# Rework of the final MLP: output-layer weight layout, the PSUM half its result lands in, and the schedule of the closing runs

A Trainium2 kernel in raw Bass, reviewed for correctness before it was run.

## The reference

~~~python
import numpy as np
import jax
import jax.numpy as jnp
def _softmax(x, axis=-1):
    return jax.nn.softmax(x, axis=axis)
def _gelu(x):
    return jax.nn.gelu(x, approximate=True)
def _silu(x):
    return jax.nn.silu(x)
def _sigmoid(x):
    return jax.nn.sigmoid(x)
def _layernorm(x, axis=-1, eps=1e-05):
    m = jnp.mean(x, axis=axis, keepdims=True)
    v = jnp.var(x, axis=axis, keepdims=True)
    return (x - m) / jnp.sqrt(v + eps)
def _scatter_add(tgt, idx, src, axis=0):
    return tgt.at[idx].add(src)
def _segment_sum(src, seg, n):
    return jax.ops.segment_sum(src, seg, n)
kernel_name = 'mk_dlrm_tower_d1_rec_r8_22454a'
def setup_inputs(seed: int=0):
    np.random.seed(seed)
    _w = jnp.asarray
    def _rec_inputs():
        import jax
        import jax.numpy as jnp
        _tk = jax.random.key(seed)
        dense_ctx = jax.random.normal(jax.random.fold_in(_tk, 190), (1024, 16), jnp.float32)
        ids = jnp.stack([jax.random.randint(jax.random.fold_in(_tk, 200 + f), (1024,), 0, v, jnp.int32) for f, v in enumerate([12500, 125000, 12500, 12500, 1000, 1250, 1250, 1250, 125000, 1250, 1250, 1250, 1000, 1000, 12500, 1000, 1000, 125000, 1000, 1000, 12500, 12500, 1250, 1250, 1000, 12500, 125000, 12500, 12500, 1000, 1000, 125000])], axis=1)
        tbl_0 = 0.05 * jax.random.normal(jax.random.fold_in(_tk, 500 + 0), (12500, 16), jnp.float32)
        tbl_1 = 0.05 * jax.random.normal(jax.random.fold_in(_tk, 500 + 1), (125000, 16), jnp.float32)
        tbl_2 = 0.05 * jax.random.normal(jax.random.fold_in(_tk, 500 + 2), (12500, 16), jnp.float32)
        tbl_3 = 0.05 * jax.random.normal(jax.random.fold_in(_tk, 500 + 3), (12500, 16), jnp.float32)
        tbl_4 = 0.05 * jax.random.normal(jax.random.fold_in(_tk, 500 + 4), (1000, 16), jnp.float32)
        tbl_5 = 0.05 * jax.random.normal(jax.random.fold_in(_tk, 500 + 5), (1250, 16), jnp.float32)
        tbl_6 = 0.05 * jax.random.normal(jax.random.fold_in(_tk, 500 + 6), (1250, 16), jnp.float32)
        tbl_7 = 0.05 * jax.random.normal(jax.random.fold_in(_tk, 500 + 7), (1250, 16), jnp.float32)
        tbl_8 = 0.05 * jax.random.normal(jax.random.fold_in(_tk, 500 + 8), (125000, 16), jnp.float32)
        tbl_9 = 0.05 * jax.random.normal(jax.random.fold_in(_tk, 500 + 9), (1250, 16), jnp.float32)
        tbl_10 = 0.05 * jax.random.normal(jax.random.fold_in(_tk, 500 + 10), (1250, 16), jnp.float32)
        tbl_11 = 0.05 * jax.random.normal(jax.random.fold_in(_tk, 500 + 11), (1250, 16), jnp.float32)
        tbl_12 = 0.05 * jax.random.normal(jax.random.fold_in(_tk, 500 + 12), (1000, 16), jnp.float32)
        tbl_13 = 0.05 * jax.random.normal(jax.random.fold_in(_tk, 500 + 13), (1000, 16), jnp.float32)
        tbl_14 = 0.05 * jax.random.normal(jax.random.fold_in(_tk, 500 + 14), (12500, 16), jnp.float32)
        tbl_15 = 0.05 * jax.random.normal(jax.random.fold_in(_tk, 500 + 15), (1000, 16), jnp.float32)
        tbl_16 = 0.05 * jax.random.normal(jax.random.fold_in(_tk, 500 + 16), (1000, 16), jnp.float32)
        tbl_17 = 0.05 * jax.random.normal(jax.random.fold_in(_tk, 500 + 17), (125000, 16), jnp.float32)
        tbl_18 = 0.05 * jax.random.normal(jax.random.fold_in(_tk, 500 + 18), (1000, 16), jnp.float32)
        tbl_19 = 0.05 * jax.random.normal(jax.random.fold_in(_tk, 500 + 19), (1000, 16), jnp.float32)
        tbl_20 = 0.05 * jax.random.normal(jax.random.fold_in(_tk, 500 + 20), (12500, 16), jnp.float32)
        tbl_21 = 0.05 * jax.random.normal(jax.random.fold_in(_tk, 500 + 21), (12500, 16), jnp.float32)
        tbl_22 = 0.05 * jax.random.normal(jax.random.fold_in(_tk, 500 + 22), (1250, 16), jnp.float32)
        tbl_23 = 0.05 * jax.random.normal(jax.random.fold_in(_tk, 500 + 23), (1250, 16), jnp.float32)
        tbl_24 = 0.05 * jax.random.normal(jax.random.fold_in(_tk, 500 + 24), (1000, 16), jnp.float32)
        tbl_25 = 0.05 * jax.random.normal(jax.random.fold_in(_tk, 500 + 25), (12500, 16), jnp.float32)
        tbl_26 = 0.05 * jax.random.normal(jax.random.fold_in(_tk, 500 + 26), (125000, 16), jnp.float32)
        tbl_27 = 0.05 * jax.random.normal(jax.random.fold_in(_tk, 500 + 27), (12500, 16), jnp.float32)
        tbl_28 = 0.05 * jax.random.normal(jax.random.fold_in(_tk, 500 + 28), (12500, 16), jnp.float32)
        tbl_29 = 0.05 * jax.random.normal(jax.random.fold_in(_tk, 500 + 29), (1000, 16), jnp.float32)
        tbl_30 = 0.05 * jax.random.normal(jax.random.fold_in(_tk, 500 + 30), (1000, 16), jnp.float32)
        tbl_31 = 0.05 * jax.random.normal(jax.random.fold_in(_tk, 500 + 31), (125000, 16), jnp.float32)
        _rk = jax.random.fold_in(_tk, 7)
        W_top1 = 0.0693375 * jax.random.normal(jax.random.fold_in(_tk, 801), (208, 512), jnp.float32)
        W_top2 = 0.0441942 * jax.random.normal(jax.random.fold_in(_tk, 802), (512, 256), jnp.float32)
        W_top3 = 0.0625 * jax.random.normal(jax.random.fold_in(_tk, 803), (256, 1), jnp.float32)
        b_top1 = jnp.zeros((512,), jnp.float32)
        b_top2 = jnp.zeros((256,), jnp.float32)
        return (dense_ctx, ids, tbl_0, tbl_1, tbl_2, tbl_3, tbl_4, tbl_5, tbl_6, tbl_7, tbl_8, tbl_9, tbl_10, tbl_11, tbl_12, tbl_13, tbl_14, tbl_15, tbl_16, tbl_17, tbl_18, tbl_19, tbl_20, tbl_21, tbl_22, tbl_23, tbl_24, tbl_25, tbl_26, tbl_27, tbl_28, tbl_29, tbl_30, tbl_31, W_top1, b_top1, W_top2, b_top2, W_top3)
    dense_ctx, ids, tbl_0, tbl_1, tbl_2, tbl_3, tbl_4, tbl_5, tbl_6, tbl_7, tbl_8, tbl_9, tbl_10, tbl_11, tbl_12, tbl_13, tbl_14, tbl_15, tbl_16, tbl_17, tbl_18, tbl_19, tbl_20, tbl_21, tbl_22, tbl_23, tbl_24, tbl_25, tbl_26, tbl_27, tbl_28, tbl_29, tbl_30, tbl_31, W_top1, b_top1, W_top2, b_top2, W_top3 = _rec_inputs()
    def _L0_rec_setup():
        import jax, jax.numpy as jnp
        import numpy as np
        B, M, D = (2048, 32, 16)
        LAYERS = [64, 64, 64]
        key = jax.random.key(seed)
        ks = jax.random.split(key, 4)
        inp = {'embeddings': jax.random.normal(ks[0], (B, M, D), dtype=jnp.float32)}
        hk_1 = M
        for i, hk in enumerate(LAYERS):
            scale = (2.0 / (M * hk_1 + hk)) ** 0.5
            inp[f'W{i}'] = jax.random.normal(ks[i + 1], (M, hk_1, hk), dtype=jnp.float32) * scale
            hk_1 = hk
        return inp
    _L0_rec_all = _L0_rec_setup()
    _L0_rec_in = {k: v for k, v in _L0_rec_all.items() if k in ('W0', 'W1', 'W2')}
    del _L0_rec_all
    return {'dense_ctx': dense_ctx, 'ids': ids, 'tbl_0': tbl_0, 'tbl_1': tbl_1, 'tbl_2': tbl_2, 'tbl_3': tbl_3, 'tbl_4': tbl_4, 'tbl_5': tbl_5, 'tbl_6': tbl_6, 'tbl_7': tbl_7, 'tbl_8': tbl_8, 'tbl_9': tbl_9, 'tbl_10': tbl_10, 'tbl_11': tbl_11, 'tbl_12': tbl_12, 'tbl_13': tbl_13, 'tbl_14': tbl_14, 'tbl_15': tbl_15, 'tbl_16': tbl_16, 'tbl_17': tbl_17, 'tbl_18': tbl_18, 'tbl_19': tbl_19, 'tbl_20': tbl_20, 'tbl_21': tbl_21, 'tbl_22': tbl_22, 'tbl_23': tbl_23, 'tbl_24': tbl_24, 'tbl_25': tbl_25, 'tbl_26': tbl_26, 'tbl_27': tbl_27, 'tbl_28': tbl_28, 'tbl_29': tbl_29, 'tbl_30': tbl_30, 'tbl_31': tbl_31, 'W_top1': W_top1, 'b_top1': b_top1, 'W_top2': W_top2, 'b_top2': b_top2, 'W_top3': W_top3, 'L0_rec_W0': _L0_rec_in['W0'], 'L0_rec_W1': _L0_rec_in['W1'], 'L0_rec_W2': _L0_rec_in['W2']}
def reference(dense_ctx, ids, tbl_0, tbl_1, tbl_2, tbl_3, tbl_4, tbl_5, tbl_6, tbl_7, tbl_8, tbl_9, tbl_10, tbl_11, tbl_12, tbl_13, tbl_14, tbl_15, tbl_16, tbl_17, tbl_18, tbl_19, tbl_20, tbl_21, tbl_22, tbl_23, tbl_24, tbl_25, tbl_26, tbl_27, tbl_28, tbl_29, tbl_30, tbl_31, W_top1, b_top1, W_top2, b_top2, W_top3, L0_rec_W0, L0_rec_W1, L0_rec_W2):
    import jax
    import jax.numpy as jnp
    def _L0_rec_ref(embeddings, W0, W1, W2):
        import jax, jax.numpy as jnp
        import numpy as np
        B, M, D = (2048, 32, 16)
        LAYERS = [64, 64, 64]
        x0 = embeddings
        xk = x0
        outs = []
        for W in (W0, W1, W2):
            xk = jax.nn.relu(jnp.einsum('bmd,bhd,mhk->bkd', x0, xk, W))
            outs.append(jnp.sum(xk, axis=2))
        return jnp.concatenate(outs, axis=1)
    e = jnp.stack([tbl_0[ids[:, 0]], tbl_1[ids[:, 1]], tbl_2[ids[:, 2]], tbl_3[ids[:, 3]], tbl_4[ids[:, 4]], tbl_5[ids[:, 5]], tbl_6[ids[:, 6]], tbl_7[ids[:, 7]], tbl_8[ids[:, 8]], tbl_9[ids[:, 9]], tbl_10[ids[:, 10]], tbl_11[ids[:, 11]], tbl_12[ids[:, 12]], tbl_13[ids[:, 13]], tbl_14[ids[:, 14]], tbl_15[ids[:, 15]], tbl_16[ids[:, 16]], tbl_17[ids[:, 17]], tbl_18[ids[:, 18]], tbl_19[ids[:, 19]], tbl_20[ids[:, 20]], tbl_21[ids[:, 21]], tbl_22[ids[:, 22]], tbl_23[ids[:, 23]], tbl_24[ids[:, 24]], tbl_25[ids[:, 25]], tbl_26[ids[:, 26]], tbl_27[ids[:, 27]], tbl_28[ids[:, 28]], tbl_29[ids[:, 29]], tbl_30[ids[:, 30]], tbl_31[ids[:, 31]]], axis=1)
    z = _L0_rec_ref(e, L0_rec_W0, L0_rec_W1, L0_rec_W2)
    z = z.reshape(z.shape[0], -1)
    h = jnp.concatenate([z, dense_ctx], axis=1)
    h = jnp.maximum(h @ W_top1 + b_top1, 0.0)
    h = jnp.maximum(h @ W_top2 + b_top2, 0.0)
    y = h @ W_top3
    return y
_drawn_inputs = setup_inputs
def setup_inputs(seed=0):
    import zlib
    import numpy as np
    out = dict(_drawn_inputs(seed))
    spreads = {'b_top1': (0.0, 2.0), 'b_top2': (0.0, 0.8)}
    factors = {'tbl_0': 8.0,
     'tbl_1': 8.0,
     'tbl_2': 8.0,
     'tbl_3': 8.0,
     'tbl_4': 8.0,
     'tbl_5': 8.0,
     'tbl_6': 8.0,
     'tbl_7': 8.0,
     'tbl_8': 8.0,
     'tbl_9': 8.0,
     'tbl_10': 8.0,
     'tbl_11': 8.0,
     'tbl_12': 8.0,
     'tbl_13': 8.0,
     'tbl_14': 8.0,
     'tbl_15': 8.0,
     'tbl_16': 8.0,
     'tbl_17': 8.0,
     'tbl_18': 8.0,
     'tbl_19': 8.0,
     'tbl_20': 8.0,
     'tbl_21': 8.0,
     'tbl_22': 8.0,
     'tbl_23': 8.0,
     'tbl_24': 8.0,
     'tbl_25': 8.0,
     'tbl_26': 8.0,
     'tbl_27': 8.0,
     'tbl_28': 8.0,
     'tbl_29': 8.0,
     'tbl_30': 8.0,
     'tbl_31': 8.0,
     'L0_rec_W0': 3.465,
     'L0_rec_W1': 8.0,
     'L0_rec_W2': 8.0,
     'dense_ctx': 7.3}
    for name, (base, spread) in spreads.items():
        noise = np.random.default_rng([zlib.crc32(name.encode()), seed]).standard_normal(out[name].shape)
        drawn = base * np.exp(spread * noise) if base else spread * noise
        out[name] = jnp.asarray(drawn.astype(out[name].dtype))
    for name, factor in factors.items():
        out[name] = (out[name] * factor).astype(out[name].dtype)
    return out
~~~

## The kernel before

This version passed the check below.

~~~python
from contextlib import ExitStack
import concourse.bass as bass
from concourse import mybir
F32 = mybir.dt.float32
I32 = mybir.dt.int32
ALU = mybir.AluOpType
ACT = mybir.ActivationFunctionType
AX_X = mybir.AxisListType.X
P = 128
BATCH = 1024
FIELDS = 32
DIM = 16
HK = 64
LAYERS = 3
THREADS = 2
ROWS = 32
COLS = ROWS * DIM
UNITS = BATCH // (THREADS * ROWS)
TILES = BATCH // P
STEPS = FIELDS // 2
B_GATHER = P // FIELDS
GATHERS = ROWS // B_GATHER
Q = P // FIELDS
Q_APART = STEPS // 2
KEPT = 2 * FIELDS + Q_APART
BLOCK = 4
BLOCKS = STEPS // BLOCK
FIRST_STEP = {1: 0, 2: 2 * BLOCK}
DOUBLES = STEPS // 2
AHEAD = 2
SUM_TILES = 4
L0_STEPS = SUM_TILES + 1
DVE_RING = 10
WARM_UP = 16
UNIT_SLOTS = 2 * STEPS + L0_STEPS
DELTA = 18
L2_SLOT = STEPS + L0_STEPS
LEAD = 5
SPLIT_BEGIN, SPLIT_PACE, SPLIT_L2 = DELTA - 15.5, 0.66, DELTA - 4
H1, H2 = 512, 256
REST = HK + DIM
MLP_CHUNKS = ((0, 512), (512, 384), (896, 128))
MLP_PARTS = [(layer, j) for layer, width in ((1, H1), (2, H2)) for j in range(width // HK)] + [(3, 0)]
MLP_STEPS = {1: 2, 2: H1 // P, 3: H2 // P}
MLP_LOADS = 16 * 6
def begin(c, j):
    return DELTA * c + UNIT_SLOTS * j
def split(c, j, layer):
    return (c, j) == (0, 0) and layer < 2
def sum_slot(c, j):
    if j < 0:
        return (-6, SPLIT_BEGIN + 4)[c]
    return begin(c, j) + (4 if j > 0 else (20, 10)[c])
def l0_slot(c, j):
    if j < 0:
        return (-L0_STEPS, SPLIT_L2 - 1.1)[c]
    return begin(c, j) + (26 if (c, j) == (0, 0) else STEPS)
def evac0_slot(c, j):
    if j < 0:
        return (-0.2, begin(1, 0) - 0.2)[c]
    return begin(c, j) + (32 if (c, j) == (0, 0) else 29)
def step_slot(c, j, layer, i):
    at = begin(c, j)
    if split(c, j, layer):
        return at + SPLIT_BEGIN + SPLIT_PACE * i
    if (c, j, layer) == (0, 0, 2):
        return at + SPLIT_L2 + i + (L0_STEPS if i >= 10 else 0)
    return at + (layer - 1) * L2_SLOT + i
def pool_doubles(c, j, layer):
    if j == 0 and layer == 1:
        return ()
    if j + AHEAD >= UNITS:
        return {1: (3, 6), 2: (3, 7)}[layer]
    return {1: (6,), 2: ((3, 7), (5,))[c]}[layer]
def by_pool(c, j, layer, i):
    return i // 2 in pool_doubles(c, j, layer)
def dve_positions(c, j, layer):
    return [i for i in range(STEPS) if not by_pool(c, j, layer, i)]
def dve_before(c, j, layer, i=0):
    whole = sum(len(dve_positions(c, n, l)) for n in range(j) for l in (1, 2))
    if layer == 2:
        whole += len(dve_positions(c, j, 1))
    return whole + sum(n < i for n in dve_positions(c, j, layer))
def pool_before(c, j, layer, i=0):
    whole = sum(len(pool_doubles(c, n, l)) for n in range(j) for l in (1, 2))
    if layer == 2:
        whole += len(pool_doubles(c, j, 1))
    return whole + sum(2 * d < i for d in pool_doubles(c, j, layer))
def dve_groups(c, j, layer):
    return [(i, 2) for i in range(0, STEPS, 2) if not by_pool(c, j, layer, i)]
def mlp_plan():
    first = [begin(c, UNITS - 1) + STEPS for c in range(THREADS)]
    last = [begin(c, UNITS) for c in range(THREADS)]
    layer1, layer2 = range(H1 // HK), range(H1 // HK, (H1 + H2) // HK)
    end = len(MLP_PARTS) - 1
    runs = [(0, first[0], [(0, i) for i in layer1[0:2]]),
            (1, first[1], [(0, i) for i in layer1[2:4]]),
            (0, last[0], [(0, i) for i in layer1[4:8]] + [(0, i) for i in layer2[0:2]]),
            (0, last[1], [(0, layer2[2])] + [(1, i) for i in layer1[0::2]] + [(2, i) for i in layer1[0::2]]
             + [(1, i) for i in layer2[0::2]] + [(0, end)] + [(2, i) for i in layer2[0::2]] + [(1, end), (2, end)]),
            (1, last[1], [(0, layer2[3])] + [(1, i) for i in layer1[1::2]] + [(2, i) for i in layer1[1::2]]
             + [(1, i) for i in layer2[1::2]] + [(2, i) for i in layer2[1::2]])]
    plan = []
    for half, at, parts in runs:
        for n, i in parts:
            steps = MLP_STEPS[MLP_PARTS[i][0]]
            one = MLP_CHUNKS[n][1] / COLS
            plan.append((at, one, half, n, i))
            at += steps * one
    return sorted(plan)
def mlp_done_order():
    ends = [(at + one * (MLP_STEPS[MLP_PARTS[i][0]] - 1), at, n, i, half) for at, one, half, n, i in mlp_plan()]
    return [(end + 1.2, n, i, half) for end, at, n, i, half in sorted(ends)]
def in_order(works):
    return [work[1:] for work in sorted(works, key=lambda work: work[0])]
def units():
    return [(c, j) for j in range(UNITS) for c in range(THREADS)]
def pe_order():
    works = []
    for c, j in [(c, -1) for c in range(THREADS)] + units():
        at = begin(c, j)
        if j >= 0:
            works += [(step_slot(c, j, layer, i), "step", c, j, layer, i) for layer in (1, 2) for i in range(STEPS)]
        if j + 1 < UNITS:
            works.append((sum_slot(c, j) + 0.5, "sums", c, j + 1, 0, 0))
            works += [(l0_slot(c, j) + i, "layer0", c, j + 1, 0, i) for i in range(L0_STEPS)]
    for number, (at, one, half, n, i) in enumerate(mlp_plan()):
        works += [(at + one * k, "mlp", number, half, n, i, k) for k in range(MLP_STEPS[MLP_PARTS[i][0]])]
    return in_order(works)
def z_slot(layer, tile):
    j = 2 * tile + 1
    return {0: evac0_slot(1, j - 1) + 4, 1: begin(1, j) + STEPS + 5, 2: begin(1, j + 1) + 2}[layer]
def act_order():
    works = []
    for c, j in [(c, -1) for c in range(THREADS)] + units():
        at = begin(c, j)
        if j >= 0:
            works.append((SPLIT_L2 - 1.1 if (c, j) == (0, 0) else at + STEPS, "finish", 1, c, j))
            works.append((at + UNIT_SLOTS, "finish", 2, c, j))
        if j + 1 < UNITS:
            works.append((sum_slot(c, j) + 1.5, "squares", 0, c, j + 1))
            works.append((evac0_slot(c, j), "finish", 0, c, j + 1))
    works += [(z_slot(layer, tile) + 1, "place", layer, tile, 0) for layer in range(LAYERS) for tile in range(TILES)]
    works += [(at, "mlp", half, n, i) for at, n, i, half in mlp_done_order()]
    return in_order(works)
def dve_order():
    works = []
    for c, j in units():
        at = begin(c, j)
        works += [(step_slot(c, j, 1, i) - LEAD, "product", c, j, 1, i, width) for i, width in dve_groups(c, j, 1)]
        earliest = SPLIT_L2 - 2 if (c, j) == (0, 0) else at + STEPS + 2.5
        works += [(max(step_slot(c, j, 2, i) - LEAD, earliest + i / 100), "product", c, j, 2, i, width)
                  for i, width in dve_groups(c, j, 2)]
    works += [(z_slot(layer, tile), "sum", layer, tile, 0, 0, 0) for layer in range(LAYERS) for tile in range(TILES)]
    return in_order(works)
def pool_order():
    works = []
    for c, j in units():
        at = begin(c, j)
        works += [(at + 2 * d - 5, "product", c, j, 1, d) for d in pool_doubles(c, j, 1)]
        works += [(max(step_slot(c, j, 2, 2 * d) - 5, SPLIT_L2 + 1 if (c, j) == (0, 0) else at + 20), "product", c, j, 2, d)
                  for d in pool_doubles(c, j, 2)]
        if j + AHEAD < UNITS:
            first, pace = ((SPLIT_L2 + 2, 1.6), (SPLIT_L2 + 14, 1.9))[c] if j == 0 else (at - 3, 3.7)
            works += [(first + pace * e, "gather", c, j + AHEAD, 0, e) for e in range(GATHERS)]
    return in_order(works)
def sp_order():
    works = []
    for c, j in units():
        at = begin(c, j)
        if j + 1 < UNITS:
            works.append((at + 22, "block", c, j + 1, 2))
            works.append((at + 26, "block", c, j + 1, 3))
        if j + 2 < UNITS:
            works.append((at + 28, "stage", c, j + 2, 0))
            works.append((at + 30, "block", c, j + 2, 0))
            works.append((at + 34, "block", c, j + 2, 1))
    works.append((begin(0, UNITS - 1) + 1, "mlp", 0, 0, 0))
    return in_order(works)
def cin_tower(nc, dense_ctx, ids, base, table, w_top1, b_top1, w_top2, b_top2, w_top3,
              w0_ab, w0_ba, w0_diag, in_pair, of_field, w1, w2, ident, out):
    with ExitStack() as ctx:
        def sb(name, shape, dt=F32):
            return ctx.enter_context(nc.sbuf_tensor(name, shape, dt))
        def psum(name, shape):
            return ctx.enter_context(nc.psum_tensor(name, shape, F32))
        def sem(name):
            return ctx.enter_context(nc.semaphore(name))
        def sems(name):
            return [sem(f"{name}{c}") for c in range(THREADS)]
        x0_rows = nc.dram_tensor("x0_rows", (THREADS * UNITS * KEPT, COLS), F32, kind="Internal").ap()
        x0_wide = sb("x0_wide", [P, THREADS, 6, BLOCK * COLS])
        dve_ring = sb("dve_ring", [P, THREADS, DVE_RING, COLS])
        pool_ring = sb("pool_ring", [P, THREADS, 2, COLS])
        gathered = sb("gathered", [P, THREADS, 2, GATHERS * DIM])
        pair_squares = sb("pair_squares", [P, THREADS, SUM_TILES, COLS])
        own_squares = sb("own_squares", [P, THREADS, COLS])
        x_sb = sb("x_sb", [P, 2, THREADS, COLS])
        layer_out = sb("layer_out", [P, LAYERS, 2, COLS])
        z_half = sb("z_half", [P, LAYERS, 2, ROWS])
        features = sb("features", [P, 2, BATCH])
        w0_sb = sb("w0_sb", [P, SUM_TILES, HK])
        w0d_sb = sb("w0d_sb", [P, HK])
        in_pair_sb = sb("in_pair_sb", [P, P])
        w_sb = [sb(f"w_sb{l}", [P, STEPS, HK]) for l in (1, 2)]
        ident_sb = sb("ident_sb", [P, P])
        idx = sb("idx", [P, THREADS * UNITS, GATHERS], I32)
        base_sb = sb("base_sb", [P, GATHERS], I32)
        acc = [psum(f"acc{i}", [P, COLS]) for i in range(2)]
        sums_ps = psum("sums_ps", [P, 2, COLS])
        x_ps = psum("x_ps", [P, 4, COLS])
        BANK = {(2, 0): 0, (1, 1): 1, (2, 1): 2, (1, 0): 3}
        w0b_sb = pool_ring[:, 0, 0, 0:SUM_TILES * HK].rearrange("p (t k) -> p t k", k=HK)
        of_field_sb = pool_ring[:, 0, 1, :].rearrange("p (t n) -> p t n", n=P)
        dense = pool_ring[:, 1, 0, 0:TILES * DIM].rearrange("p (t f) -> p t f", f=DIM)
        free0 = x0_wide[:, 0, 0:2, :].rearrange("p a n -> p (a n)")
        taken = [0]
        def mlp(n, rows=P):
            taken[0] += n
            return free0[0:rows, taken[0] - n:taken[0]]
        wt1 = mlp(2 * H1).rearrange("p (c j) -> p c j", c=2)
        wt2 = mlp(H1 // P * H2).rearrange("p (c j) -> p c j", j=H2)
        wt3 = mlp(H2 // P)
        b1 = mlp(H1 // HK)
        b2 = mlp(H2 // HK)
        y_sb = mlp(BATCH, 1)
        h1 = x0_wide[:, 1, 0:2, :].rearrange("p a (c n) -> p (a c) n", n=BATCH)
        h2 = pair_squares[:, 0].rearrange("p (c s) n -> p c (s n)", c=H2 // P)
        mlp_banks = [sums_ps[:, 0, :], sums_ps[:, 1, :], x_ps[:, BANK[1, 0], :], x_ps[:, BANK[2, 0], :]]
        mlp_starts = [(n, i) for _, _, _, n, i in mlp_plan()]
        mlp_ends = [(n, i) for _, n, i, _ in mlp_done_order()]
        def mlp_bank(n, i):
            return mlp_banks[mlp_starts.index((n, i)) % len(mlp_banks)]
        def mlp_count(n, i):
            return mlp_ends.index((n, i)) + 1
        weights = sem("weights")
        weights_b = sem("weights_b")
        step_weights = sem("step_weights")
        w0_added = sem("w0_added")
        w0_halved = sem("w0_halved")
        w0_summed = sem("w0_summed")
        idx_loaded = sem("idx_loaded")
        idx_made = sem("idx_made")
        rows_gathered = [sems(f"rows_gathered{h}_") for h in range(2)]
        x0_staged = sems("x0_staged")
        near_loaded = sems("near_loaded")
        x0_loaded = [sems(f"x0_loaded{i}_") for i in range(6)]
        sums_made = sem("sums_made")
        squares_made = sem("squares_made")
        dve_made = sems("dve_made")
        dve_used = sems("dve_used")
        pool_made = sems("pool_made")
        pool_used = sems("pool_used")
        layer0_done = sems("layer0_done")
        x_ps_made = {l: sems(f"x_ps_made{l}_") for l in (1, 2)}
        x_sb_made = {l: sems(f"x_sb_made{l}_") for l in (1, 2)}
        out_made = [sems(f"out_made{l}_") for l in range(LAYERS)]
        z_half_made = [sem(f"z_half_made{l}") for l in range(LAYERS)]
        z_made = [sem(f"z_made{l}") for l in range(LAYERS)]
        dense_loaded = sem("dense_loaded")
        mlp_loaded = sem("mlp_loaded")
        dense_turned = sem("dense_turned")
        dense_made = sem("dense_made")
        mlp_done = sem("mlp_done")
        hidden_made = sem("hidden_made")
        y_written = sem("y_written")
        def block_slot(j, block):
            return 2 * (j % 2) + block if block < 2 else 2 + block
        def block_loads(j, block):
            return 16 * (j + 1 if block >= 2 else j // 2 + 1)
        def wait_block(eng, c, j, block):
            eng.wait_ge(x0_loaded[block_slot(j, block)][c], block_loads(j, block))
        def wait_first_step(eng, c, j):
            eng.wait_ge(near_loaded[c], 16 * (j + 1))
        def wait_layer(eng, layer, c, j):
            if layer == 0:
                eng.wait_ge(layer0_done[c], j + 1)
            elif by_pool(c, j, layer, STEPS - 1):
                eng.wait_ge(pool_used[c], pool_before(c, j, layer, STEPS))
            else:
                eng.wait_ge(dve_used[c], dve_before(c, j, layer, STEPS))
        def step_at(layer, i):
            return (FIRST_STEP[layer] + i) % STEPS
        def x0_step(c, j, layer, i, width=1):
            t = step_at(layer, i)
            return x0_wide[:, c, block_slot(j, t // BLOCK), (t % BLOCK) * COLS:(t % BLOCK + width) * COLS]
        def sum_number(c, j):
            return THREADS * j + c
        def sum_banks(c, j):
            if (c, j) == (1, 0):
                return BANK[1, 1]
            return BANK[2, 0] if c == 0 and j != 1 else BANK[2, 1]
        def out_half(c):
            return slice(c * HK, (c + 1) * HK)
        def made_in(c, j, layer):
            if split(c, j, layer):
                first, second = slice(0, COLS // 2), slice(COLS // 2, COLS)
                return [(first, acc[0][out_half(0), first]), (second, acc[1][out_half(1), second])]
            return [(slice(0, COLS), acc[j % 2][out_half(c), :])]
        block = ctx.enter_context(nc.Block())
        @block.sync
        def _(sp):
            def rows_of(c, j):
                return x0_rows[(THREADS * j + c) * KEPT:(THREADS * j + c + 1) * KEPT, :]
            def stage(c, j):
                sp.wait_ge(rows_gathered[j % 2][c], 16 * GATHERS * (j // 2 + 1))
                rows, wide = rows_of(c, j), GATHERS * DIM
                sp.dma_start(bass.AP(rows.tensor, rows.offset, [[wide, P], [FIELDS * COLS, 2], [1, wide]]),
                             gathered[:, c, j % 2, :].unsqueeze(1).broadcast_to([P, 2, wide])).then_inc(x0_staged[c], 16)
                again = Q_APART * B_GATHER
                sp.dma_start(bass.AP(rows.tensor, rows.offset + 2 * FIELDS * COLS, [[wide, again], [1, wide]]),
                             gathered[0:again, c, j % 2, :]).then_inc(x0_staged[c], 16)
            def load_steps(c, j, t, n, done):
                rows = rows_of(c, j)
                src = bass.AP(rows.tensor, rows.offset + t * COLS,
                              [[COLS, FIELDS], [Q_APART * COLS, Q], [1, n * COLS]])
                sp.dma_start(x0_step(c, j, 1, t, n), src).then_inc(done, 16)
            def load_first_step(c, j):
                load_steps(c, j, 0, 1, near_loaded[c])
            def load_block(c, j, blk):
                first = 1 if blk == 0 else 0
                load_steps(c, j, blk * BLOCK + first, BLOCK - first, x0_loaded[block_slot(j, blk)][c])
            def block_read(c, j, blk):
                last = (BLOCK * blk - FIRST_STEP[2]) % STEPS + BLOCK
                sp.wait_ge(dve_made[c], dve_before(c, j, 2, last))
                if pool_before(c, j, 2, last):
                    sp.wait_ge(pool_made[c], pool_before(c, j, 2, last))
            sp.dma_start(idx[:], ids).then_inc(idx_loaded, 16)
            sp.dma_start(base_sb[:], base).then_inc(idx_loaded, 16)
            sp.dma_start(dense, dense_ctx.rearrange("(t p) f -> p t f", p=P)).then_inc(dense_loaded, 16)
            sp.dma_start(ident_sb[:], ident).then_inc(weights, 16)
            sp.dma_start(w0_sb[:], w0_ab).then_inc(weights_b, 16)
            sp.dma_start(w0b_sb, w0_ba).then_inc(weights_b, 16)
            sp.dma_start(of_field_sb, of_field).then_inc(weights, 16)
            sp.dma_start(w0d_sb[:], w0_diag).then_inc(weights, 16)
            sp.dma_start(in_pair_sb[:], in_pair).then_inc(weights, 16)
            sp.dma_start(w_sb[0][:], w1).then_inc(step_weights, 16)
            sp.dma_start(w_sb[1][:], w2).then_inc(step_weights, 16)
            stage(0, 0)
            sp.wait_ge(x0_staged[0], 32)
            load_first_step(0, 0)
            load_block(0, 0, 0)
            load_block(0, 0, 1)
            stage(1, 0)
            load_block(0, 0, 2)
            sp.wait_ge(x0_staged[1], 32)
            load_first_step(1, 0)
            load_block(0, 0, 3)
            load_block(1, 0, 0)
            load_block(1, 0, 1)
            stage(0, 1)
            load_block(1, 0, 2)
            sp.wait_ge(x0_staged[0], 64)
            load_first_step(0, 1)
            load_block(1, 0, 3)
            load_block(0, 1, 0)
            load_block(0, 1, 1)
            stage(1, 1)
            sp.wait_ge(x0_staged[1], 64)
            load_first_step(1, 1)
            load_block(1, 1, 0)
            load_block(1, 1, 1)
            for work, c, j, blk in in_order_of_sp:
                if work == "stage":
                    stage(c, j)
                elif work == "block":
                    if blk < 2:
                        block_read(c, j - 2, blk)
                        if blk == 0:
                            sp.wait_ge(x0_staged[c], 32 * (j + 1))
                            load_first_step(c, j)
                    else:
                        block_read(c, j - 1, blk)
                    load_block(c, j, blk)
                else:
                    block_read(0, UNITS - 2, 1)
                    sp.dma_start(wt1[:, 0, :], w_top1[0:P, :]).then_inc(mlp_loaded, 16)
                    sp.dma_start(wt1[0:REST, 1, :], w_top1[P:, :]).then_inc(mlp_loaded, 16)
                    sp.dma_start(wt2, w_top2.rearrange("(c p) j -> p c j", p=P)).then_inc(mlp_loaded, 16)
                    sp.dma_start(wt3, w_top3).then_inc(mlp_loaded, 16)
                    sp.dma_start(b1, b_top1).then_inc(mlp_loaded, 16)
                    sp.dma_start(b2, b_top2).then_inc(mlp_loaded, 16)
            for n, (first, rows) in enumerate(MLP_CHUNKS):
                sp.wait_ge(hidden_made, mlp_count(n, len(MLP_PARTS) - 1))
                sp.dma_start(out[first:first + rows, :].rearrange("n a -> a n"),
                             y_sb[:, first:first + rows]).then_inc(y_written, 16)
            sp.wait_ge(y_written, 16 * len(MLP_CHUNKS))
        @block.gpsimd
        def _(pool):
            def gather(c, j, e):
                if e == 0 and j >= 2:
                    pool.wait_ge(x0_staged[c], 32 * (j - 1))
                unit = THREADS * j + c
                pool.indirect_dma_start(
                    gathered[:, c, j % 2, e * DIM:(e + 1) * DIM], None, table,
                    bass.IndirectOffsetOnAxis(ap=idx[:, unit, e:e + 1], axis=0)).then_inc(rows_gathered[j % 2][c], 16)
            def product(c, j, layer, d):
                if d == pool_doubles(c, j, layer)[0]:
                    pool.wait_ge(x_sb_made[layer][c], 2 * (j + 1))
                if layer == 1:
                    wait_block(pool, c, j, 2 * d // BLOCK)
                n = pool_before(c, j, layer, 2 * d)
                if n:
                    pool.wait_ge(pool_used[c], n)
                nc.gpsimd.tensor_tensor(
                    pool_ring[:, c], x0_step(c, j, layer, 2 * d, 2).rearrange("p (s n) -> p s n", n=COLS),
                    x_sb[:, layer - 1, c, :].unsqueeze(1).broadcast_to([P, 2, COLS]),
                    ALU.mult).then_inc(pool_made[c], 1)
            pool.wait_ge(idx_loaded, 32)
            nc.gpsimd.tensor_tensor(idx[:, 0, :], idx[:, 0, :], base_sb[:], ALU.add).then_inc(idx_made, 1)
            pool.wait_ge(idx_made, 1)
            for e in range(GATHERS):
                gather(0, 0, e)
            rest = base_sb[:].unsqueeze(1).broadcast_to([P, THREADS * UNITS - 1, GATHERS])
            nc.gpsimd.tensor_tensor(idx[:, 1:, :], idx[:, 1:, :], rest, ALU.add).then_inc(idx_made, 1)
            pool.wait_ge(idx_made, 2)
            for c, j in ((1, 0), (0, 1), (1, 1)):
                for e in range(GATHERS):
                    gather(c, j, e)
            pool.wait_ge(w0_summed, 1)
            for work, c, j, layer, i in in_order_of_pool:
                if work == "gather":
                    gather(c, j, i)
                else:
                    product(c, j, layer, i)
        @block.scalar
        def _(act):
            def squares(c, j):
                n = sum_number(c, j)
                act.wait_ge(sums_made, 4 * (n + 1))
                bank = sum_banks(c, j)
                nc.scalar.activation(pair_squares[:, c, 0:2, :], x_ps[:, bank:bank + 2, :],
                                     ACT.Square).then_inc(squares_made, 1)
                nc.scalar.activation(pair_squares[:, c, 2:4, :], sums_ps[:], ACT.Square).then_inc(squares_made, 1)
                wait_first_step(act, c, j)
                nc.scalar.activation(own_squares[:, c, :], x0_step(c, j, 1, 0), ACT.Square,
                                     scale=Q ** -0.5).then_inc(squares_made, 1)
            def finish(layer, c, j):
                h, tile = j % 2, j // 2
                wait_layer(act, layer, c, j)
                if layer == 0 and c == 0 and j > 0:
                    act.wait_ge(squares_made, 3 * sum_number(1, j) + 1)
                if layer == 0 and c == 1 and 0 < j < UNITS - 1:
                    act.wait_ge(squares_made, 3 * sum_number(0, j + 1) + 1)
                if layer == 1 and j < UNITS - 1 and (c, j) != (0, 0):
                    act.wait_ge(squares_made, 3 * sum_number(c, j + 1) + 1)
                if layer < 2:
                    for half in range(2):
                        for cols, part in made_in(c, j, layer):
                            done = nc.scalar.activation(x_ps[out_half(half), BANK[layer + 1, c], cols], part, ACT.Relu)
                        done.then_inc(x_ps_made[layer + 1][c], 1)
                if tile > 0:
                    act.wait_ge(z_half_made[layer], tile)
                for cols, part in made_in(c, j, layer):
                    done = nc.scalar.activation(layer_out[out_half(c), layer, h, cols], part, ACT.Relu)
                done.then_inc(out_made[layer][c], 1)
                if layer < 2:
                    act.wait_ge(out_made[layer][c], j + 1)
                    for half in range(2):
                        nc.scalar.copy(x_sb[out_half(half), layer, c, :],
                                       layer_out[out_half(c), layer, h, :]).then_inc(x_sb_made[layer + 1][c], 1)
            def place(layer, tile):
                act.wait_ge(z_half_made[layer], tile + 1)
                rows = slice(HK, P) if layer == 1 else slice(0, HK)
                to = features[rows, layer // 2, tile * P:(tile + 1) * P].rearrange("k (h c r) -> k h c r", h=2, c=2)
                for c in range(THREADS):
                    nc.scalar.copy(to[:, :, c, :], z_half[out_half(c), layer, :, :]).then_inc(z_made[layer], 1)
            def hidden(half, n, i):
                (layer, j), (first, rows) = MLP_PARTS[i], MLP_CHUNKS[n]
                act.wait_ge(mlp_done, mlp_count(n, i))
                bank = mlp_bank(n, i)
                if layer == 3:
                    nc.scalar.copy(y_sb[:, first:first + rows], bank[0:1, 0:rows]).then_inc(hidden_made, 1)
                else:
                    bias, dst = ((b1, h1), (b2, h2))[layer - 1]
                    nc.scalar.activation(dst[out_half(j % 2), j // 2, first:first + rows], bank[out_half(half), 0:rows],
                                         ACT.Relu, bias=bias[out_half(half), j:j + 1]).then_inc(hidden_made, 1)
            act.wait_ge(w0_added, 1)
            nc.scalar.mul(w0_sb[:], w0_sb[:], 0.5).then_inc(w0_halved, 1)
            act.wait_ge(dense_turned, 1)
            for h in range(2):
                nc.scalar.copy(features[HK:REST, 1, h * COLS:(h + 1) * COLS], sums_ps[0:DIM, h, :]).then_inc(dense_made, 1)
            for work, *at in in_order_of_act:
                if work == "squares":
                    squares(*at[1:])
                elif work == "finish":
                    finish(*at)
                elif work == "place":
                    place(*at[:2])
                else:
                    hidden(*at)
        @block.vector
        def _(dve):
            def product(c, j, layer, i, width):
                if i == dve_groups(c, j, layer)[0][0]:
                    dve.wait_ge(x_ps_made[layer][c], 2 * (j + 1))
                if layer == 1 and (i % BLOCK == 0 or by_pool(c, j, layer, i - 1)):
                    wait_block(dve, c, j, i // BLOCK)
                    if i == 0:
                        wait_first_step(dve, c, j)
                n = dve_before(c, j, layer, i)
                if n + width > DVE_RING:
                    dve.wait_ge(dve_used[c], n + width - DVE_RING)
                slot = n % DVE_RING
                nc.vector.tensor_tensor(
                    dve_ring[:, c, slot:slot + width, :],
                    x0_step(c, j, layer, i, width).rearrange("p (s n) -> p s n", n=COLS),
                    x_ps[:, BANK[layer, c], :].unsqueeze(1).broadcast_to([P, width, COLS]),
                    ALU.mult).then_inc(dve_made[c], width)
            def sum_over_d(layer, tile):
                for c in range(THREADS):
                    dve.wait_ge(out_made[layer][c], 2 * tile + 2)
                if tile > 0:
                    dve.wait_ge(z_made[layer], 2 * tile)
                nc.vector.tensor_reduce(z_half[:, layer].rearrange("p h r -> p (h r)"),
                                        layer_out[:, layer].rearrange("p h (r d) -> p (h r) d", d=DIM),
                                        AX_X, ALU.add).then_inc(z_half_made[layer], 1)
            dve.wait_ge(weights_b, 32)
            nc.vector.tensor_tensor(w0_sb[:], w0_sb[:], w0b_sb, ALU.add).then_inc(w0_added, 1)
            dve.wait_ge(dense_made, 2)
            dve.wait_ge(w0_summed, 1)
            nc.vector.tensor_tensor(w0d_sb[:], w0d_sb[:], sums_ps[:, 0, 0:HK], ALU.subtract).then_inc(w0_added, 1)
            for work, c, j, layer, i, width in in_order_of_dve:
                if work == "product":
                    product(c, j, layer, i, width)
                else:
                    sum_over_d(c, j)
        @block.tensor
        def _(pe):
            def sums(c, j):
                n = sum_number(c, j)
                wait_first_step(pe, c, j)
                if n:
                    pe.wait_ge(squares_made, 3 * n)
                if c == 0 and j > 1:
                    pe.wait_ge(dve_made[0], dve_before(0, j - 1, 1))
                    pe.wait_ge(dve_made[1], dve_before(1, j - 2, 2))
                if c == 1 and j > 0 or (c, j) == (0, 1):
                    pe.wait_ge(dve_made[0], dve_before(0, j - 1, 2))
                    if j > 1:
                        pe.wait_ge(dve_made[1], dve_before(1, j - 1, 1))
                bank = sum_banks(c, j)
                for q in range(SUM_TILES):
                    to = x_ps[:, bank + q, :] if q < 2 else sums_ps[:, q - 2, :]
                    rows = slice(q * FIELDS, (q + 1) * FIELDS)
                    nc.tensor.matmul(to, in_pair_sb[rows, :], x0_step(c, j, 1, 0)[rows, :],
                                     start=True, stop=True).then_inc(sums_made, 1)
            def accumulate(c, j, layer, w, x, first, last):
                for cols, part in made_in(c, j, layer):
                    done = nc.tensor.matmul(part, w, x[:, cols], start=first, stop=last)
                return done
            def layer0(c, j, i):
                if i == 0:
                    if j > 1:
                        pe.wait_ge(out_made[2][c], j - 1)
                    if (c, j) == (1, 1):
                        pe.wait_ge(out_made[1][0], 1)
                    pe.wait_ge(squares_made, 3 * sum_number(c, j) + 1)
                if i >= 2:
                    pe.wait_ge(squares_made, 3 * sum_number(c, j) + (2 if i < SUM_TILES else 3))
                if i < SUM_TILES:
                    accumulate(c, j, 0, w0_sb[:, i, :], pair_squares[:, c, i, :], i == 0, False)
                else:
                    accumulate(c, j, 0, w0d_sb[:], own_squares[:, c, :], False, True).then_inc(layer0_done[c], 1)
            def step(c, j, layer, i):
                if i == 0:
                    pe.wait_ge(out_made[layer - 1][c], j + 1)
                if (c, j, layer, i) == (0, 0, 1, 0):
                    pe.wait_ge(step_weights, 32)
                w = w_sb[layer - 1][:, step_at(layer, i), :]
                first, last = i == 0, i == STEPS - 1
                if by_pool(c, j, layer, i):
                    if i % 2 == 0:
                        pe.wait_ge(pool_made[c], pool_before(c, j, layer, i) + 1)
                    done = accumulate(c, j, layer, w, pool_ring[:, c, i % 2, :], first, last)
                    if i % 2:
                        done.then_inc(pool_used[c], 1)
                else:
                    at, width = [group for group in dve_groups(c, j, layer) if group[0] <= i][-1]
                    n = dve_before(c, j, layer, at)
                    if i == at:
                        pe.wait_ge(dve_made[c], n + width)
                    done = accumulate(c, j, layer, w, dve_ring[:, c, n % DVE_RING + i - at, :], first, last)
                    if i == at + width - 1:
                        done.then_inc(dve_used[c], width)
            def mlp_step(number, half, n, i, k):
                (layer, j), (first, rows) = MLP_PARTS[i], MLP_CHUNKS[n]
                cols, w_cols = slice(first, first + rows), slice(j * HK, (j + 1) * HK)
                bank = mlp_bank(n, i)[out_half(half), 0:rows]
                if number == 0 and k == 0:
                    pe.wait_ge(mlp_loaded, MLP_LOADS)
                    pe.wait_ge(squares_made, 3 * THREADS * UNITS)
                    pe.wait_ge(dve_made[1], dve_before(1, UNITS - 2, 2, STEPS))
                    pe.wait_ge(pool_made[1], pool_before(1, UNITS - 2, 2, STEPS))
                    pe.wait_ge(dve_made[0], dve_before(0, UNITS - 1, 2))
                if number == len(mlp_banks) - 1 and k == 0:
                    pe.wait_ge(dve_made[0], dve_before(0, UNITS - 1, 2, STEPS))
                if number >= len(mlp_banks) and k == 0:
                    pe.wait_ge(hidden_made, mlp_count(*mlp_starts[number - len(mlp_banks)]))
                if layer == 1:
                    if k == 0:
                        for l in range(LAYERS):
                            pe.wait_ge(z_made[l], 2 * (first + rows) // P)
                    rows_in = slice(0, REST if k else P)
                    w, x = wt1[rows_in, k, w_cols], features[rows_in, k, cols]
                elif layer == 2:
                    for before in (2 * k, 2 * k + 1):
                        pe.wait_ge(hidden_made, mlp_count(n, MLP_PARTS.index((1, before))))
                    w, x = wt2[:, k, w_cols], h1[:, k, cols]
                else:
                    for before in (2 * k, 2 * k + 1):
                        pe.wait_ge(hidden_made, mlp_count(n, MLP_PARTS.index((2, before))))
                    w, x, bank = wt3[:, k:k + 1], h2[:, k, cols], bank[0:1, :]
                done = nc.tensor.matmul(bank, w, x, start=(k == 0), stop=(k == MLP_STEPS[layer] - 1))
                if k == MLP_STEPS[layer] - 1:
                    done.then_inc(mlp_done, 1)
            pe.wait_ge(dense_loaded, 16)
            pe.wait_ge(weights, 16 * 4)
            for t in range(TILES):
                last = nc.tensor.matmul(sums_ps[0:DIM, t // 4, t % 4 * P:(t % 4 + 1) * P],
                                        dense[:, t, :], ident_sb[:], start=True, stop=True)
            last.then_inc(dense_turned, 1)
            pe.wait_ge(w0_halved, 1)
            pe.wait_ge(dense_made, 2)
            for t in range(SUM_TILES):
                last = nc.tensor.matmul(sums_ps[:, 0, 0:HK], of_field_sb[:, t, :], w0_sb[:, t, :],
                                        start=(t == 0), stop=(t == SUM_TILES - 1))
            last.then_inc(w0_summed, 1)
            pe.wait_ge(rows_gathered[0][0], 16 * GATHERS)
            for _ in range(WARM_UP):
                nc.tensor.matmul(acc[1][:, 0:P], ident_sb[:], ident_sb[:], start=True, stop=True)
            pe.wait_ge(w0_added, 2)
            for work, *at in in_order_of_pe:
                if work == "sums":
                    sums(*at[:2])
                elif work == "layer0":
                    layer0(at[0], at[1], at[3])
                elif work == "step":
                    step(*at)
                else:
                    mlp_step(*at)
in_order_of_pe, in_order_of_act, in_order_of_dve = pe_order(), act_order(), dve_order()
in_order_of_pool, in_order_of_sp = pool_order(), sp_order()
def kernel(**inputs):
    import numpy as np
    import concourse.bacc as bacc
    from concourse.bass_utils import run_bass_kernel_spmd
    w0 = np.asarray(inputs["L0_rec_W0"])
    p, step = np.meshgrid(np.arange(P), np.arange(STEPS), indexing="ij")
    field_at = (p // Q + step + Q_APART * (p % Q)) % FIELDS
    field = field_at[:, 0]
    a, b = np.triu_indices(FIELDS, 1)
    slot = np.arange(len(a))
    arrays = {"w0_diag": w0[field, field], "ident": np.eye(P, dtype=np.float32)}
    for name, values in (("w0_ab", w0[a, b]), ("w0_ba", w0[b, a])):
        tiles = np.zeros((P, SUM_TILES, HK), np.float32)
        tiles[slot % P, slot // P] = values
        arrays[name] = tiles
    arrays["of_field"] = np.zeros((P, SUM_TILES, P), np.float32)
    arrays["of_field"][slot % P, slot // P] = (a[:, None] == field) | (b[:, None] == field)
    arrays["in_pair"] = np.concatenate([arrays["of_field"][:, q, q * FIELDS:(q + 1) * FIELDS].T for q in range(Q)])
    for name in ("b_top1", "b_top2"):
        arrays[name] = np.tile(np.asarray(inputs[name]).reshape(-1, HK).T, (2, 1))
    arrays["W_top3"] = np.asarray(inputs["W_top3"]).reshape(-1, P).T
    for name in ["dense_ctx", "W_top1", "W_top2"]:
        arrays[name] = np.asarray(inputs[name])
    tables = [np.asarray(inputs[f"tbl_{f}"]) for f in range(FIELDS)]
    arrays["table"] = np.concatenate(tables)
    starts = np.concatenate([[0], np.cumsum([len(rows) for rows in tables])[:-1]]).astype(np.int32)
    arrays["base"] = np.repeat(np.repeat(starts, B_GATHER)[:, None], GATHERS, axis=1)
    ids = np.asarray(inputs["ids"]).reshape(THREADS * UNITS, B_GATHER, GATHERS, FIELDS)
    arrays["ids"] = ids.transpose(3, 1, 0, 2).reshape(P, THREADS * UNITS, GATHERS)
    for layer in (1, 2):
        arrays[f"w{layer}"] = np.asarray(inputs[f"L0_rec_W{layer}"])[field_at, p % HK]
    nc = bacc.Bacc("TRN2", target_bir_lowering=False, num_devices=1)
    ap, feed = {}, {}
    for name, value in arrays.items():
        feed[f"in_{name}"] = np.ascontiguousarray(value)
        ap[name] = nc.dram_tensor(f"in_{name}", value.shape, mybir.dt.from_np(value.dtype), kind="ExternalInput").ap()
    out = nc.dram_tensor("out_y", (BATCH, 1), F32, kind="ExternalOutput").ap()
    cin_tower(nc, ap["dense_ctx"], ap["ids"], ap["base"], ap["table"], ap["W_top1"], ap["b_top1"],
              ap["W_top2"], ap["b_top2"], ap["W_top3"], ap["w0_ab"], ap["w0_ba"], ap["w0_diag"], ap["in_pair"], ap["of_field"],
              ap["w1"], ap["w2"], ap["ident"], out)
    result = run_bass_kernel_spmd(nc, [feed], core_ids=[0])
    return result.results[0]["out_y"]
~~~

## The change

The output layer of the MLP may now run in either half of the PE columns, so its three chunks can be spread over the two concurrent closing runs instead of all queuing in half 0. `W_top3` is zero-padded to 64 columns, so the matmul fills a whole 64-partition half, and ScalarE reads the single useful row at partition 0 or 64. In `mlp_plan`, chunk 0's output moves into the half-1 run right after the chunk-1 first-layer parts, and chunk 2's output closes that run. This shortens the tail and lets the first output DMA leave earlier.

~~~diff
--- before.py
+++ after.py
@@ -96,11 +96,11 @@
     runs = [(0, first[0], [(0, i) for i in layer1[0:2]]),
             (1, first[1], [(0, i) for i in layer1[2:4]]),
             (0, last[0], [(0, i) for i in layer1[4:8]] + [(0, i) for i in layer2[0:2]]),
             (0, last[1], [(0, layer2[2])] + [(1, i) for i in layer1[0::2]] + [(2, i) for i in layer1[0::2]]
-             + [(1, i) for i in layer2[0::2]] + [(0, end)] + [(2, i) for i in layer2[0::2]] + [(1, end), (2, end)]),
-            (1, last[1], [(0, layer2[3])] + [(1, i) for i in layer1[1::2]] + [(2, i) for i in layer1[1::2]]
-             + [(1, i) for i in layer2[1::2]] + [(2, i) for i in layer2[1::2]])]
+             + [(1, i) for i in layer2[0::2]] + [(2, i) for i in layer2[0::2]] + [(1, end)]),
+            (1, last[1], [(0, layer2[3])] + [(1, i) for i in layer1[1::2]] + [(0, end)] + [(2, i) for i in layer1[1::2]]
+             + [(1, i) for i in layer2[1::2]] + [(2, i) for i in layer2[1::2]] + [(2, end)])]
     plan = []
     for half, at, parts in runs:
         for n, i in parts:
             steps = MLP_STEPS[MLP_PARTS[i][0]]
@@ -219,9 +219,9 @@
             taken[0] += n
             return free0[0:rows, taken[0] - n:taken[0]]
         wt1 = mlp(2 * H1).rearrange("p (c j) -> p c j", c=2)
         wt2 = mlp(H1 // P * H2).rearrange("p (c j) -> p c j", j=H2)
-        wt3 = mlp(H2 // P)
+        wt3 = mlp(H2 // P * HK).rearrange("p (c k) -> p c k", k=HK)
         b1 = mlp(H1 // HK)
         b2 = mlp(H2 // HK)
         y_sb = mlp(BATCH, 1)
         h1 = x0_wide[:, 1, 0:2, :].rearrange("p a (c n) -> p (a c) n", n=BATCH)
@@ -469,9 +469,9 @@
                 (layer, j), (first, rows) = MLP_PARTS[i], MLP_CHUNKS[n]
                 act.wait_ge(mlp_done, mlp_count(n, i))
                 bank = mlp_bank(n, i)
                 if layer == 3:
-                    nc.scalar.copy(y_sb[:, first:first + rows], bank[0:1, 0:rows]).then_inc(hidden_made, 1)
+                    nc.scalar.copy(y_sb[:, first:first + rows], bank[half * HK:half * HK + 1, 0:rows]).then_inc(hidden_made, 1)
                 else:
                     bias, dst = ((b1, h1), (b2, h2))[layer - 1]
                     nc.scalar.activation(dst[out_half(j % 2), j // 2, first:first + rows], bank[out_half(half), 0:rows],
                                          ACT.Relu, bias=bias[out_half(half), j:j + 1]).then_inc(hidden_made, 1)
@@ -609,9 +609,9 @@
                     w, x = wt2[:, k, w_cols], h1[:, k, cols]
                 else:
                     for before in (2 * k, 2 * k + 1):
                         pe.wait_ge(hidden_made, mlp_count(n, MLP_PARTS.index((2, before))))
-                    w, x, bank = wt3[:, k:k + 1], h2[:, k, cols], bank[0:1, :]
+                    w, x = wt3[:, k, :], h2[:, k, cols]
                 done = nc.tensor.matmul(bank, w, x, start=(k == 0), stop=(k == MLP_STEPS[layer] - 1))
                 if k == MLP_STEPS[layer] - 1:
                     done.then_inc(mlp_done, 1)
             pe.wait_ge(dense_loaded, 16)
@@ -660,9 +660,10 @@
     arrays["of_field"][slot % P, slot // P] = (a[:, None] == field) | (b[:, None] == field)
     arrays["in_pair"] = np.concatenate([arrays["of_field"][:, q, q * FIELDS:(q + 1) * FIELDS].T for q in range(Q)])
     for name in ("b_top1", "b_top2"):
         arrays[name] = np.tile(np.asarray(inputs[name]).reshape(-1, HK).T, (2, 1))
-    arrays["W_top3"] = np.asarray(inputs["W_top3"]).reshape(-1, P).T
+    arrays["W_top3"] = np.zeros((P, H2 // P, HK), np.float32)
+    arrays["W_top3"][:, :, 0] = np.asarray(inputs["W_top3"]).reshape(-1, P).T
     for name in ["dense_ctx", "W_top1", "W_top2"]:
         arrays[name] = np.asarray(inputs[name])
     tables = [np.asarray(inputs[f"tbl_{f}"]) for f in range(FIELDS)]
     arrays["table"] = np.concatenate(tables)
~~~

## The check

The check is the build for the chip, then a run in the instruction-level simulator with its race detector on. The run must end, and the outputs must be finite and agree with the reference within bounds. The ways it can end:

A. it passes
B. a data race: two accesses to the same memory (SBUF, PSUM or DRAM) that nothing orders, a PSUM bank conflict among them
C. a semaphore race: a wait that different increments can meet, or an increment or clear that is not ordered with a wait and can change what the wait sees
D. deadlock or hang: instructions wait on each other for ever, whether the build finds the cycle, the simulator stops, or the run times out
E. NaN or inf turns up in an output or on the way
F. wrong values: finite, but they differ from the reference by more than the check allows
G. a read of memory that was never written or still holds another tile's data, or an access out of bounds
H. the build refuses the kernel: no space, an operand or instruction that the hardware rules do not allow, or a check of the builder such as low-precision accumulation
I. the chip stops the program with an error

## The review, before the run

**Shapes and layout.** `wt3` is `[128, 2, 64]` on both sides of its DMA. The carve-out from `free0` is 1024 + 1024 + 128 + 8 + 4 + 1024 = 3212 of 4096 columns, so it fits. `y_sb` moves by 126 columns and stays in slot 1, which `block_read(0, UNITS - 2, 1)` frees before the loads. Safe.

**Output layer numerics.** The matmul writes 64 partitions of `bank[out_half(half)]`. Column 0 of `wt3[:, k, :]` carries the real weights, and ScalarE reads row `half * HK`. The zero columns are finite. Safe.

**Data waits.** `(0, 12)` needs `(0, 8)` to `(0, 11)`, whose counts are 9 to 12, long met when it starts. Layer-2 parts need layer-1 parts whose last steps come earlier on PE. Safe.

**Bank reuse.** This deserves the least trust. A part takes `mlp_banks[number % 4]`. Its first step waits `pe.wait_ge(hidden_made, mlp_count(*mlp_starts[number - len(mlp_banks)]))`. PE runs in order, so part `number - 4` must have its last matmul earlier in PE order than the first step of `number`. Nothing asserts this; only the plan's times give it.

With `last[1]` = 610 and `one` = 1, 0.75, 0.25 for the three chunks:

- Half 0: `(0,10)` at 610; chunk-1 layer-1 parts 614–620; chunk-2 layer-1 parts 620–622; `(1,8)` at 622; `(1,10)` at 625; `(2,8)` at 628; `(2,10)` at 629; `(1,12)` at 630.
- Half 1: `(0,11)` at 610; chunk-1 layer-1 parts 614–620; `(0,12)` at 620; `(2,1)`, `(2,3)`, `(2,5)`, `(2,7)` at 622, 622.5, 623, 623.5; `(1,9)` at 624; `(1,11)` at 627; `(2,9)` at 630; `(2,11)` at 631; `(2,12)` at 632.

Sorted, the numbers from 20 are: `(2,0)` 20, `(0,12)` 21, `(2,2)` 22, `(2,4)` 23, `(2,6)` 24, `(2,1)` 25, `(1,8)` 26, `(2,3)` 27, `(2,5)` 28, `(2,7)` 29, `(1,9)` 30.

Numbers 21 to 29 each follow the end of the part four before them. For example, 25 starts at 622 and 21 ends at 621; 29 starts at 623.5 and 25 ends at 622.25.

Number 30 breaks the rule. `(1,9)` step 0 sits at 624 and reuses bank 2 from number 26, `(1,8)`. The steps of `(1,8)` are at 622, 622.75, 623.5 and 624.25, so its last matmul comes after the wait in PE program order.

The counts confirm it. Twenty-nine parts end before 624.25, so `mlp_count(1, 8)` is 30. PE stops at `hidden_made >= 30` having raised `mlp_done` to 29. ScalarE evacuates those 29 and then stops in `hidden(0, 1, 8)` at `act.wait_ge(mlp_done, mlp_count(n, i))`, which is also 30. Only PE raises `mlp_done` and only ScalarE raises `hidden_made`, so neither advances. SP sends chunk 0 (count 23) and then waits for ever on chunk 1.

In the earlier plan the two halves moved in step: `(1,8)` and `(1,9)` were 28 and 29, both at 622. Number 32 started at 628, well after 28 ended at 624.25, so this cycle is new.

**Order of ends.** A second flaw lies behind the first. `(2,9)` and `(1,12)` both start at 630 and both end at 630.75. `sorted(plan)` puts `(2,9)` first because 0.25 < 0.75, and PE's stable sort keeps that. `sorted(ends)` puts `(1,12)` first because it compares `n` next. ScalarE would take the 36th `mlp_done`, which belongs to `(2,9)`, as leave to read the bank of `(1,12)` while its last matmul writes there. That would be a PSUM race, but PE never gets that far.

**Semaphore sources.** Each of the two counters has one in-order producer engine, so no semaphore race is seen.

Chances: A 2%, B 4%, C 1%, D 90%, E 0.5%, F 1%, G 0.5%, H 0.7%, I 0.3%.

Forecast: D

## The result

The version deadlocked.

~~~text
DeadlockException: Deadlock detected!
simulate(): machine quiescent with 15 timeline(s) still parked — deadlock:
  core 0 I-2619: parked on SemWait { wait: SyncWait { sync_type: semaphore, id: 164, ant_name: Some("mlp_done"), wait_mode: sem_ge_imm, wait_value: Some(30), wait_reg: None }, receive_overhead_ns: 8 }
  core 0 I-2621: parked on DeviceAcquire { device: Engine { engine: Activation, component: WAIT_STAGE }, role: OTHER, parts: DeviceParts { mask: 65535, mode: 0 } }
  core 0 I-2623: parked on DeviceAcquire { device: Engine { engine: Activation, component: WAIT_STAGE }, role: OTHER, parts: DeviceParts { mask: 65535, mode: 0 } }
  core 0 I-2625: parked on DeviceAcquire { device: Engine { engine: Activation, component: WAIT_STAGE }, role: OTHER, parts: DeviceParts { mask: 65535, mode: 0 } }
  core 0 I-2627: parked on DeviceAcquire { device: Engine { engine: Activation, component: WAIT_STAGE }, role: OTHER, parts: DeviceParts { mask: 65535, mode: 0 } }
  core 0 I-2629: parked on DeviceAcquire { device: Engine { engine: Activation, component: WAIT_STAGE }, role: OTHER, parts: DeviceParts { mask: 65535, mode: 0 } }
  core 0 I-2631: parked on DeviceAcquire { device: Engine { engine: Activation, component: WAIT_STAGE }, role: OTHER, parts: DeviceParts { mask: 65535, mode: 0 } }
  core 0 I-2633: parked on DeviceAcquire { device: Engine { engine: Activation, component: WAIT_STAGE }, role: OTHER, parts: DeviceParts { mask: 65535, mode: 0 } }
  core 0 I-2635: parked on DeviceAcquire { device: Engine { engine: Activation, component: WAIT_STAGE }, role: OTHER, parts: DeviceParts { mask: 65535, mode: 0 } }
  core 0 I-591: parked on SemWait { wait: SyncWait { sync_type: semaphore, id: 165, ant_name: Some("hidden_made"), wait_mode: sem_ge_imm, wait_value: Some(36), wait_reg: None }, receive_overhead_ns: 0 }
  core 0 I-6249: parked on SemWait { wait: SyncWait { sync_type: semaphore, id: 165, ant_name: Some("hidden_made"), wait_mode: sem_ge_imm, wait_value: Some(30), wait_reg: None }, receive_overhead_ns: 12 }
  core 0 I-6365: parked on SemWait { wait: SyncWait { sync_type: semaphore, id: 97, ant_name: Some("barrier_Pool_Activation_PE_DVE_SP_release"), wait_mode: sem_ge_imm, wait_value: Some(1), wait_reg: None }, receive_overhead_ns: 11 }
  core 0 I-6369: parked on SemWait { wait: SyncWait { sync_type: semaphore, id: 96, ant_name: Some("barrier_Pool_Activation_PE_DVE_SP_gather"), wait_mode: sem_ge_imm, wait_value: Some(4), wait_reg: None }, receive_overhead_ns: 8 }
  Core 0: ACT waits for PE, PE waits for ACT.
[cut]
~~~

## The repair

A later version passed the same check. Against the failing version:

~~~diff
--- before.py
+++ after.py
@@ -96,21 +96,24 @@
     runs = [(0, first[0], [(0, i) for i in layer1[0:2]]),
             (1, first[1], [(0, i) for i in layer1[2:4]]),
             (0, last[0], [(0, i) for i in layer1[4:8]] + [(0, i) for i in layer2[0:2]]),
+            (1, last[1], [(0, layer2[3])] + [(1, i) for i in layer1[1::2]] + [(2, i) for i in layer1[1::2]]
+             + [(1, i) for i in layer2[1::2]] + [(0, end)] + [(2, i) for i in layer2[1::2]]),
             (0, last[1], [(0, layer2[2])] + [(1, i) for i in layer1[0::2]] + [(2, i) for i in layer1[0::2]]
-             + [(1, i) for i in layer2[0::2]] + [(2, i) for i in layer2[0::2]] + [(1, end)]),
-            (1, last[1], [(0, layer2[3])] + [(1, i) for i in layer1[1::2]] + [(0, end)] + [(2, i) for i in layer1[1::2]]
-             + [(1, i) for i in layer2[1::2]] + [(2, i) for i in layer2[1::2]] + [(2, end)])]
-    plan = []
+             + [(1, i) for i in layer2[0::2]] + [(2, i) for i in layer2[0::2]] + [(1, end), (2, end)])]
+    plan, until = [], {}
     for half, at, parts in runs:
         for n, i in parts:
             steps = MLP_STEPS[MLP_PARTS[i][0]]
             one = MLP_CHUNKS[n][1] / COLS
+            if i == end:
+                at = max([at] + [until[n, before] for before in layer2 if (n, before) in until])
             plan.append((at, one, half, n, i))
             at += steps * one
+            until[n, i] = at
     return sorted(plan)
 def mlp_done_order():
-    ends = [(at + one * (MLP_STEPS[MLP_PARTS[i][0]] - 1), at, n, i, half) for at, one, half, n, i in mlp_plan()]
-    return [(end + 1.2, n, i, half) for end, at, n, i, half in sorted(ends)]
+    ends = [(at + one * (MLP_STEPS[MLP_PARTS[i][0]] - 1), n, i, half) for at, one, half, n, i in mlp_plan()]
+    return [(end + 1.2, n, i, half) for end, n, i, half in sorted(ends, key=lambda part: part[0])]
 def in_order(works):
     return [work[1:] for work in sorted(works, key=lambda work: work[0])]
 def units():
~~~

## Which parts matter

Each of these was run through the same check:

- only the part of the repair at lines 99 to 103 (from `(0, last[1], [(0, layer2[2])] + [(1, i) for i in layer1[0::2]] + [(2, `) of the failing version: failed with a data race ("PsumBankConflict: PSUM bank conflict (core 0): Activation READ(sums_ps) and the earlier PE WRITE(sums_ps) both use PSUM bank 2, partitions 0-31, and nothing orders them: the earlier instruction is PE instruction #1457 and engine Activation is only synchronized with PE instructions through #1456. Two engines may not access one 2048-byte PSUM bank within the same 32-partition quadrant at the same time, reads included and whether or not their bytes overlap (here partitions 0-63 on PE and 0-0 on Activation): the bank is one single-ported RAM per partition an")

## Why

**The fault.** The new runs in `mlp_plan` put the two halves out of step, while four PSUM banks are still handed out by part number: `mlp_banks[mlp_starts.index((n, i)) % len(mlp_banks)]`. Before its first matmul, part `number` waits on `mlp_count(*mlp_starts[number - len(mlp_banks)])`. Because PE runs in order, that earlier part must already have issued its last matmul.

`last[1]` is 18 + 37 × 16 = 610. Inserting `(0, end)` in half 1 costs two slots. It delays that half's chunk-2 first-layer parts to 622–624, and `(1,9)` to 624. In half 0, `(1,8)` runs from 622 with steps of 0.75. Sorted, `(1,8)` is number 26 and `(1,9)` is number 30, so they share a bank.

**Order of events.** In PE order, the waiter comes first: step 0 of `(1,9)` at 624, with its wait on `hidden_made`. The last step of `(1,8)`, which raises `mlp_done`, is at 624.25, behind that wait. In ScalarE order, 29 parts end before 624.25, so `hidden(0, 1, 8)` is the 30th evacuation. It needs `mlp_done` at 30 before it can raise `hidden_made` to 30.

PE therefore holds at `hidden_made >= 30` with `mlp_done` at 29, and ScalarE holds at `mlp_done >= 30` with `hidden_made` at 29. The tool prints both waits and "ACT waits for PE, PE waits for ACT." The third wait, `hidden_made` at 36, is SP waiting for chunk 1: `(1,12)` is 36th in the done order. SP and the end barriers only follow from the cycle.

**The repair, run lists.** They put the halves back in step. Both do chunk-2 first-layer parts at 620–622, then `(1,8)` and `(1,9)` at 622 as numbers 28 and 29. Number 30 becomes `(1,10)` at 625, reusing the bank of `(2,6)`, which ended at 621.75. Every later number likewise starts after the end of the part four before it. The partial run with only lines 99 to 103 reports no deadlock but a PSUM conflict, so this part does break the cycle.

**The repair, sort key.** That conflict is a second fault, already present in the failing version. `(2,9)` and `(1,12)` both start at 630 and end at 630.75. The plan sorts `(2,9)` first (0.25 < 0.75), and PE's stable sort keeps that. The old `sorted(ends)` compares `n` next and puts `(1,12)` first, so ScalarE takes the 36th `mlp_done`, raised by `(2,9)`, for the end of `(1,12)`.

With the repaired runs `(1,12)` is number 36, hence `sums_ps[:, 0, :]`, half 0, row 0. The message agrees: PE on partitions 0-63, Activation on 0-0, synchronized one PE instruction short. `sorted(ends, key=lambda part: part[0])` leaves ties in plan order, which is PE's order. Both are cures, not silencers.

**What plays no part.** Dropping `at` from the tuples has no effect once the key is the end alone. By arithmetic, the `until` lines only move `(2,12)` from 631.5 to 632. Without them its last step ties with the end of `(2,11)` at 631.75, and plan order already puts `(2,11)` first. The run lists plus the sort key, without the `max`, should pass; not run. The sort key alone should leave the deadlock; not run. The `wt3` padding and the row at `half * HK` are unchanged by the repair and pass with it.

## On a chip

The deadlock would also hang a chip: by the code, each of the two in-order engines waits for an increment that stands behind the other's wait, and the Trainium skill's "Debugging Trainium Hangs" names unsatisfiable semaphore waits as a usual cause of kernel hangs. The second fault would do harm too where the accesses overlap: the skill's "PSUM — Partial Sum Buffer" says that a ScalarE read colliding with a TensorE write in one bank and quadrant raises `PSUM_COLLISION` and mostly returns wrong data.

## The review in hindsight

The review was right in letter and cause. The deciding step was to turn the plan into slot numbers and test each part against the one four before it. That gave number 30, `(1,9)`, at 624 against the last step of number 26, `(1,8)`, at 624.25. Its predicted wait values, 30 on `mlp_done` and 30 on `hidden_made`, are those in the tool's message.

It also held the second flaw in reserve: "`sorted(plan)` puts `(2,9)` first because 0.25 < 0.75", while `sorted(ends)` "compares `n` next". The run of the partial repair failed on a conflict that fits this tie. Its 36th `mlp_done` matches the printed SP wait of 36. No real flaw shows in the steps that the runs bear on.

## What to carry to other kernels

When a schedule is edited as a list of time slots, recompute the part numbers, and for each shared buffer check that the last use by the previous owner precedes the new owner's wait in the same engine's order. Parts of different length running side by side can reverse that order though every dependency on data still holds. Where one counter stands for the completion of many parts, make the consumer's count order come from the producer's exact issue order, ties included. After breaking a deadlock, check again: the run of the partial repair reached a race that the deadlock had hidden.
